# A change to a kernel

A Trainium2 kernel in raw Bass. Each change is traced through the code before it is run; then its result is given, and at the end why.

## The inputs

From the reference program:

~~~python
kernel_name = 'mk_metaformer_d2_conv_nchw256_c907f2'
~~~

The reference program's inputs, by name, type and shape:

~~~text
x: float32 [1, 256, 64, 64]
L0_conv_w_qkv: float32 [768, 256]
L0_conv_w_proj: float32 [256, 256]
L0_conv_temperature: float32 [8, 1, 1]
L0_ffn_router_w: float32 [8, 256]
L0_ffn_w1: float32 [8, 256, 256]
L0_ffn_b1: float32 [8, 256]
L0_ffn_w2: float32 [8, 256, 256]
L0_ffn_b2: float32 [8, 256]
L1_conv_theta_w: float32 [128, 256]
L1_conv_theta_b: float32 [128]
L1_conv_phi_w: float32 [128, 256]
L1_conv_phi_b: float32 [128]
L1_conv_g_w: float32 [128, 256]
L1_conv_g_b: float32 [128]
L1_conv_wz_w: float32 [256, 128]
L1_conv_wz_b: float32 [256]
L1_ffn_Wg: float32 [256, 8]
L1_ffn_bg: float32 [8]
L1_ffn_W1: float32 [8, 256, 1024]
L1_ffn_b1: float32 [8, 1024]
L1_ffn_W2: float32 [8, 1024, 256]
L1_ffn_b2: float32 [8, 256]
~~~

## The kernel

This version passes the check below. Parts that the changes do not touch are left out, as marked.

~~~python
from contextlib import ExitStack
import concourse.bass as bass
from concourse import mybir
F32 = mybir.dt.float32
F16 = mybir.dt.float16
BF16 = mybir.dt.bfloat16
I32 = mybir.dt.int32
ACT = mybir.ActivationFunctionType
ALU = mybir.AluOpType
AX = mybir.AxisListType
ds = bass.ds
P = 128
D = 256
KB = D // P
HW = 64
S = HW * HW
NT = S // P
# ... lines 18 to 24 left out
W_SCALE = 64.0
QK_SCALE = 64.0
# ... lines 27 to 29 left out
VN = 2 * DH + 1
V_LO = slice(0, DH)
V_HI = slice(DH, 2 * DH)
GROUP = 2
NGRP = NT // GROUP
CHUNK = 512
# ... lines 36 to 42 left out
def semaphore(nc, name):
    IN_USE.append(nc.alloc_semaphore(name))
    return IN_USE[-1]
# ... lines 46 to 54 left out
        def _(pool):
            pool.memset(ident32[:, :], 0.0).then_inc(ident_zero, 1)
            pool.memset(ident16[:, :], 0.0).then_inc(ident_zero, 1)
            pool.wait_ge(ident_zero, 2)
            for m in (ident32, ident16):
                pool.affine_select(out=m[:, :], in_=m[:, :], compare_op=ALU.not_equal, fill=1.0,
                                   base=0, pattern=[[-1, P]], channel_multiplier=1).then_inc(ident_done, 1)
            pool.wait_ge(ident_done, 2)
def make_qkv(nc, x_dram, w_dram, temp_dram, ident32, ident16, xc, wn, tau, qk, vs):
# ... lines 64 to 69 left out
    ctx = ExitStack()
    with ctx:
        sb = lambda name, shape, dt=F32: ctx.enter_context(nc.sbuf_tensor("qkv_" + name, shape, dt))
        ps = lambda name, shape: ctx.enter_context(nc.psum_tensor("qkv_" + name, shape, F32))
        sem = lambda name: semaphore(nc, "qkv_" + name)
# ... lines 75 to 88 left out
        pt = [ps(f"pt{u}", [P, 512]) for u in range(2)]
# ... lines 90 to 117 left out
        block = ctx.enter_context(nc.Block())
# ... lines 119 to 127 left out
        def _(sp):
            src = x_dram.rearrange("b (k p) h w -> p (b k) (h w)", p=P)
            sp.dma_start(wn[:, :, :], w_dram.rearrange("(m p) c -> p m c", p=P)).then_inc(w_in, 16)
            for g in range(NG):
                sp.dma_start(xc[:, :, chunk(g)], src[:, :, chunk(g)]).then_inc(x_in[g], 16)
            sp.dma_start(tau[:, :], temp_dram.rearrange("h a b -> (h a b)").partition_broadcast(P)).then_inc(t_in, 16)
# ... lines 134 to 258 left out
        def _(pool):
            def x_low(g):
                pool.wait_ge(xh_ready, g + 1)
                for k in range(KB):
                    last = pool.tensor_tensor(by_row(xl, g)[:, k], in_place(g)[:, k], by_row(xh, g)[:, k], ALU.subtract)
                last.then_inc(xl_ready, 1)
            def heads_low(g):
                for i in range(GT):
                    to = halves(g * GT + i)
                    pool.wait_ge(q_high, g * GT + i + 1)
                    pool.tensor_tensor(to[:, 1:3], by_kind(raw[g % 2][:, i, :]), to[:, 0:4:3], ALU.subtract
                                       ).then_inc(q_low, 1)
            pool.memset(vs[:, :, :, 2 * DH:VW], 1.0).then_inc(made, 1)
            for g in range(EARLY):
                x_low(g)
            for g in range(NG):
                if EARLY <= g + 3 < NG:
                    x_low(g + 3)
                heads_low(g)
            pool.wait_ge(made, 2)
            pool.wait_ge(q_low, NT)
        @block.tensor
        def _(pe):
            def turn(g):
                pe.wait_ge(xl_ready, g + 1)
                for n in range(g * GT // 2, (g + 1) * GT // 2):
                    if n >= 2:
                        pe.wait_ge(counted, 2 * (n - 1))
                    for t in (2 * n, 2 * n + 1):
                        for k in range(KB):
                            to = pt[n % 2][:, t % 2 * D + k * P:t % 2 * D + (k + 1) * P]
# ... lines 290 to 322 left out
def attention(nc, qk, vs, tau, ident16, aout, sorted_rows):
    ctx = ExitStack()
    with ctx:
        sb = lambda name, shape, dt: ctx.enter_context(nc.sbuf_tensor(name, shape, dt))
        ps = lambda name, shape, dt=F32: ctx.enter_context(nc.psum_tensor(name, shape, dt))
        sem = lambda name: semaphore(nc, name)
        GC = GROUP * CHUNK
# ... lines 330 to 348 left out
        turned = ps("turned", [P, GT, P], F16)
# ... lines 350 to 372 left out
        block = ctx.enter_context(nc.Block())
# ... lines 374 to 414 left out
        def _(act):
# ... lines 416 to 430 left out
            def step(c, u, more, before=True):
                for g in range(NGRP):
# ... lines 433 to 435 left out
                    act.activation(prob[g % PBUF][:, :], scores[g % 2][:, :], ACT.Exp,
                                   scale=1.0 / (QK_SCALE * QK_SCALE)).then_inc(prob_ready, 1)
# ... lines 438 to 533 left out
        def _(pe):
# ... lines 535 to 546 left out
            def times_v(c, g, u):
                pe.wait_ge(low_ready, c * NGRP + g + 1)
                for i in range(GROUP):
# ... lines 550 to 557 left out
                    for j in range(SPT):
                        cols = slice(i * CHUNK + j * P, i * CHUNK + (j + 1) * P)
                        to = outp[:, u, j * VN:(j + 1) * VN]
# ... lines 561 to 592 left out
E_N = 8
TOP = 2
ET = P
REGION = S
MAXT = (TOP * S + E_N * (ET - 1)) // ET
SROWS = E_N * REGION + P
NR = 4
RW = D + 1 + NR
SPARE = TOP * S
YROWS = SPARE + 2 * NR * P
BIG = 1e30
G = 8
NGR = NT // G
RING = 2 * G
def turn_and_split_weights(nc, name, weights, ident32):
    N = len(weights)
    ctx = ExitStack()
    with ctx:
        sb = lambda n, shape, dt: ctx.enter_context(nc.sbuf_tensor(name + n, shape, dt))
        wn = [sb(f"wn{i}", [P, rows // P, cols], F32) for i, (_, rows, cols, _, _) in enumerate(weights)]
        wt = [sb(f"wt{i}", [P, cols // P, rows], F32) for i, (_, rows, cols, _, _) in enumerate(weights)]
        pt = [ctx.enter_context(nc.psum_tensor(name + f"pt{i}", [P, 512], F32)) for i in range(N)]
        w_in = [semaphore(nc, name + f"w_in{i}") for i in range(N)]
        turned = semaphore(nc, name + "turned")
# ... lines 617 to 619 left out
        block = ctx.enter_context(nc.Block())
        @block.sync
        def _(sp):
            for i, (w_dram, _, _, _, _) in enumerate(weights):
                sp.dma_start(wn[i][:, :, :], w_dram.rearrange("(m p) c -> p m c", p=P)).then_inc(w_in[i], 16)
        @block.tensor
        def _(pe):
            for i, (_, rows, cols, _, _) in enumerate(weights):
                pe.wait_ge(w_in[i], 16)
                for k in range(cols // P):
                    for m in range(rows // P):
                        last = pe.transpose(pt[i][:, k * rows + m * P:k * rows + (m + 1) * P],
                                            wn[i][:, m, k * P:(k + 1) * P], ident32[:, :])
                last.then_inc(turned, 1)
        @block.vector
        def _(dve):
            for i, (_, rows, cols, _, _) in enumerate(weights):
                dve.wait_ge(turned, i + 1)
                dve.tensor_scalar(wt[i][:, :, :], pt[i][:, 0:rows * cols // P].rearrange("p (k r) -> p k r", r=rows),
                                  W_SCALE, None, ALU.mult).then_inc(scaled, 1)
            for i, (_, _, _, high, _) in enumerate(weights):
                dve.wait_ge(scaled, i + 1)
                dve.tensor_copy(high, wt[i][:, :, :]).then_inc(high_ready, 1)
            for i, (_, _, _, high, low) in enumerate(weights):
                dve.wait_ge(high_ready, i + 1)
                dve.tensor_tensor(low, wt[i][:, :, :], high, ALU.subtract).then_inc(low_ready, 1)
            dve.wait_ge(low_ready, N)
def project_attention(nc, x_dram, w_dram, aout, ident32, tok, stats):
    ctx = ExitStack()
    with ctx:
        sb = lambda name, shape, dt: ctx.enter_context(nc.sbuf_tensor(name, shape, dt))
        ps = lambda name, shape: ctx.enter_context(nc.psum_tensor(name, shape, F32))
        sem = lambda name: semaphore(nc, name)
# ... lines 653 to 667 left out
        summed = sem("pj_summed")
        block = ctx.enter_context(nc.Block())
# ... lines 670 to 672 left out
        def _(sp):
            src = x_dram.rearrange("b (k p) h w -> p (b k) (h w)", p=P)
            with sp.Fori(0, NG // 2) as it:
                for u in range(2):
                    sp.wait_ge(x_turned, (it * 2 + u + 1) * GT)
                    sp.dma_start(xg[u][:, :, :], src[:, :, ds((it * 2 + u) * GT * P, GT * P)]).then_inc(x_in[u], 16)
        @block.scalar
        def _(act):
            for q in range(AQ):
                c = slice(q * AC, (q + 1) * AC)
                act.activation(ah[:, :, c], aout[:, :, c], ACT.Copy).then_inc(ah_ready, 1)
            with act.Fori(0, NG // 2) as it:
                for u in range(2 * GT):
                    tile = it * (2 * GT) + u
                    act.wait_ge(x_turned, tile + 1 + 2 * GT)
                    act.sem_inc(x_going, 1)
                    act.activation(tok[:, ds(tile, 1), :].squeeze(1), px[u % 2][:, 0:D], ACT.Copy).then_inc(x_taken, 1)
        @block.vector
        def _(dve):
            for q in range(AQ):
                dve.wait_ge(ah_ready, q + 1)
                dve.tensor_tensor(al[:, :, q * AC:(q + 1) * AC], aout[:, :, q * AC:(q + 1) * AC],
                                  ah[:, :, q * AC:(q + 1) * AC], ALU.subtract).then_inc(al_ready, 1)
            dve.sem_inc(summed, 2)
            with dve.Fori(0, NG // 2) as it:
                for u in range(2 * GT):
                    tile = it * (2 * GT) + u
                    dve.wait_ge(x_taken, tile + 1)
                    dve.wait_ge(pe_ready, tile + 1)
                    t = tok[:, ds(tile, 1), :].squeeze(1)
                    dve.scalar_tensor_tensor(out=t, in0=pp[u % 2][:, 0:D], scalar=1.0 / W_SCALE, in1=t,
                                             op0=ALU.mult, op1=ALU.add).then_inc(summed, 1)
                    dve.wait_ge(summed, tile + 3)
                    dve.bn_stats(stats[:, ds(tile, 1), :].squeeze(1), t)
        @block.tensor
        def _(pe):
            pe.sem_inc(x_turned, 2 * GT)
            pe.wait_ge(al_ready, AQ)
            with pe.Fori(0, NG // 2) as it:
                for u in range(2):
                    pe.wait_ge(x_in[u], it * 16 + 16)
                    for t in range(GT):
                        i = u * GT + t
                        tile = it * (2 * GT) + i
                        pe.wait_ge(summed, tile + 1)
# ... lines 718 to 728 left out
def make_routing_constants(nc, below, ones, steps, first, tile_no, tok2, base):
    made = semaphore(nc, "rc_set")
    with nc.sbuf_tensor("rc_regions", [P, E_N], F32) as regions, nc.Block() as block:
        @block.gpsimd
        def _(pool):
            pool.memset(ones[:, :], 1.0).then_inc(made, 1)
            pool.iota(regions[:, :], pattern=[[REGION, E_N]], base=0, channel_multiplier=0,
                      allow_small_or_imprecise_dtypes=True).then_inc(made, 1)
            pool.wait_ge(made, 2)
            pool.affine_select(out=below[:, :], in_=ones[:, :], compare_op=ALU.is_gt, fill=0.0, base=0,
                               pattern=[[1, P]], channel_multiplier=-1).then_inc(made, 1)
            pool.affine_select(out=base[:, :], in_=regions[:, :], compare_op=ALU.is_ge, fill=0.0, base=0,
                               pattern=[[0, E_N]], channel_multiplier=-1).then_inc(made, 1)
            pool.iota(steps[:, :], pattern=[[ET, S // ET]], base=0, channel_multiplier=0,
                      allow_small_or_imprecise_dtypes=True).then_inc(made, 1)
            pool.iota(first[:, :], pattern=[[-1, E_N]], base=E_N, channel_multiplier=0,
                      allow_small_or_imprecise_dtypes=True).then_inc(made, 1)
            pool.iota(tile_no[:, :], pattern=[[1, MAXT]], base=0, channel_multiplier=0,
                      allow_small_or_imprecise_dtypes=True).then_inc(made, 1)
            pool.iota(tok2[:, :], pattern=[[TOP * P, NT]], base=0, channel_multiplier=TOP,
# ... lines 749 to 755 stand in the diff
    ctx = ExitStack()
    with ctx:
        sb = lambda n, shape, dt=F32: ctx.enter_context(nc.sbuf_tensor(name + n, shape, dt))
        ps = lambda n, shape, dt=F32: ctx.enter_context(nc.psum_tensor(name + n, shape, dt))
        sem = lambda n: semaphore(nc, name + n)
        A = [P, G, E_N]
# ... lines 762 to 774 left out
        tails = rows[:, :, D:RW]
# ... lines 776 to 797 left out
        pl = [ps(f"pl{u}", [P, G, 2 * E_N]) for u in range(2)]
        pr = ps("pr", [P, 512])
        pt = ps("pt", [P, 512])
        pb = ps("pb", [P, 512])
        gate_in = sem("gate_in")
        gate_step = sem("gate_step")
        eps_set = sem("eps_set")
# ... lines 805 to 810 stand in the diff
        hi_ready = sem("hi_ready")
        row_ready = sem("row_ready")
        kept = sem("kept")
        turned = sem("turned")
# ... lines 815 to 817 left out
        exped = sem("exped")
# ... lines 819 to 825 left out
        block = ctx.enter_context(nc.Block())
# ... lines 827 to 843 left out
        def _(sp):
            with nc.allow_non_contiguous_dma(reason="the gate's few weights"):
                src = gate_dram.rearrange("e (k p) -> p k e", p=P) if gate_by_expert else \
                    gate_dram.rearrange("(k p) e -> p k e", p=P)
                for k in range(KB):
                    sp.dma_start(gate[:, k, :], src[:, k, :]).then_inc(gate_in, 16)
            if gate_bias_dram is not None:
                sp.dma_start(bias[:, :], gate_bias_dram.partition_broadcast(P)).then_inc(gate_in, 16)
            sp.dma_start(b1n[:, :], b1_dram.rearrange("e (n p) -> (e n) p", p=P)).then_inc(b_in, 16)
            for i, (src, hi, lo, width) in enumerate(parts):
# ... lines 854 to 859 stand in the diff
            n = 0
            def link(ins):
                nonlocal n
                n += 1
                ins.then_inc(step, 1)
                dve.wait_ge(step, n)
                return n
            per_tile = lambda x: x.unsqueeze(2).broadcast_to(A)
            per_expert = lambda x: x[:, :].unsqueeze(1).broadcast_to(A)
            both = lambda x: x.unsqueeze(1).broadcast_to([P, TOP, G, E_N])
            def prepare(t):
                row = halves[:, t % RING, :]
                dve.wait_ge(xn_ready, t + 1)
                if t >= RING:
                    dve.wait_ge(sent[t % RING], 16 * TOP * (t // RING))
# ... lines 875 to 878 left out
                dve.tensor_tensor(row[:, D:2 * D], xn[t % NX][:, :], row[:, 0:D], ALU.subtract).then_inc(kept, 1)
            def low(i):
                src, hi, lo, width = parts[i]
# ... lines 882 to 890 left out
            def route(g):
                dve.wait_ge(multiplied, G * (g + 1))
# ... lines 893 to 897 left out
                if by_probs:
# ... lines 899 to 901 left out
                    dve.wait_ge(exped, g + 1)
# ... lines 903 to 909 left out
                marks[g, "mask"] = link(dve.tensor_tensor(mask[:, :, :], hot[:, 0, :, :], hot[:, 1, :, :], ALU.add))
                t0, s0 = g * G, g * G % RING
                w = [weights[i][:, t0:t0 + G] for i in range(TOP)]
                if by_probs:
                    link(dve.tensor_tensor(r[:, :], best[:, 0, :], best[:, 1, :], ALU.add))
                    link(dve.tensor_scalar(r[:, :], r[:, :], 1e-12, None, ALU.max))
                    link(dve.reciprocal(r[:, :], r[:, :]))
                    dve.tensor_tensor(w[0], best[:, 0, :], r[:, :], ALU.mult)
                    dve.tensor_tensor(w[1], best[:, 1, :], r[:, :], ALU.mult)
# ... lines 919 to 927 stand in the diff
                link(dve.tensor_reduce(place[:, :, :], prod[:, :, :, :], AX.X, ALU.add))
                if g >= 2:
# ... lines 930 to 940 stand in the diff
                OV = [P, E_N, S // ET]
                link(dve.tensor_tensor(over[:, :, :], cnt[:, :].unsqueeze(2).broadcast_to(OV),
                                       steps[:, :].unsqueeze(1).broadcast_to(OV), ALU.is_gt))
                link(dve.tensor_reduce(tiles[:, :], over[:, :, :], AX.X, ALU.add))
# ... lines 945 to 969 left out
            dve.reciprocal(rstd[:, :], sd[:, :]).then_inc(norm_step, 1)
# ... lines 971 to 973 left out
            dve.wait_ge(gate_in, 16 * (KB + (gate_bias_dram is not None)))
            dve.tensor_scalar(gate[:, :, :], gate[:, :, :], W_SCALE, None, ALU.mult).then_inc(gate_step, 1)
# ... lines 976 to 998 left out
        def _(act):
            def normed(t):
                if t >= NX:
                    act.wait_ge(kept, t - NX + 1)
                act.activation(xn[t % NX][:, :], tok[:, t, :], ACT.Identity, bias=shift[:, t:t + 1],
                               scale=rstd[:, t:t + 1]).then_inc(xn_ready, 1)
            def take(t):
                act.wait_ge(turned, t + 1)
                if t >= 2:
                    act.wait_ge(multiplied, t - 1)
                act.activation(xt[t % 2][:, :, :], px[t % 2][:, :, :], ACT.Copy).then_inc(xt_ready, 1)
# ... lines 1010 to 1012 left out
            def weigh(g):
# ... lines 1014 to 1016 left out
                else:
                    act.wait_ge(step, marks[g, "gap"])
                    act.activation(r[:, :], r[:, :], ACT.Exp, scale=1.0 / W_SCALE).then_inc(exped, 1)
# ... lines 1020 to 1039 left out
        def _(pe):
            def turn(t):
# ... lines 1042 to 1046 left out
                last.then_inc(turned, 1)
            def mult(t):
                pe.wait_ge(xt_ready, t + 1)
                if t % G == 0 and t >= 2 * G:
                    pe.wait_ge(slots_ready, t // G - 1)
# ... lines 1052 to 1055 left out
            def rank(g):
                pe.wait_ge(step, marks[g, "mask"])
                every = lambda x, k: x.unsqueeze(1).broadcast_to([P, k, E_N])
                to = lambda t: pr[:, t * E_N:G * E_N].rearrange("p (t e) -> p t e", e=E_N)
# ... lines 1060 to 1067 left out
            pe.transpose(pb[:, 0:E_N * NF], b1n[:, :], ident32[0:E_N * NF, 0:E_N * NF]).then_inc(b_turned, 1)
# ... lines 1069 to 1078 left out
            pe.matmul(pt[:, 0:E_N], ones[:, :], seen[NGR % 2][:, :], start=True, stop=True).then_inc(totalled, 1)
        @block.gpsimd
        def _(pool):
            for t in range(NT):
                pool.wait_ge(slots_ready, t // G + 1)
                for i in range(TOP):
                    to = bass.IndirectOffsetOnAxis(ap=slots[t // G % 2][:, i, t % G:t % G + 1], axis=0)
                    pool.indirect_dma_start(out=sorted_dram, out_offset=to, in_=rows[:, t % RING, :], in_offset=None
# ... lines 1087 to 1093 stand in the diff
    U = 2 * NR
    ctx = ExitStack()
    with ctx:
        sb = lambda n, shape, dt: ctx.enter_context(nc.sbuf_tensor(name + n, shape, dt))
# ... lines 1098 to 1104 stand in the diff
        w1c = [sb(f"w1c{u}", [P, 2, KB, F], F16) for u in range(2)]
        dest = [sb(f"dest{u}", [P, 1], I32) for u in range(U)]
        hf = [sb(f"hf{u}", [P, 2, ET], F32) for u in range(4)]
        hh = [sb(f"hh{u}", [P, NF, ET], F16) for u in range(2)]
        hl = [sb(f"hl{u}", [P, NF, ET], F16) for u in range(2)]
        yo = [sb(f"yo{u}", [P, D], F32) for u in range(NY)]
        px = [ps(f"px{u}", [P, 2 * KB, ET], F16) for u in range(2)]
        ph = [ps(f"ph{u}", [P, 512]) for u in range(4)]
        py = [ps(f"py{u}", [P, 512]) for u in range(2)]
        b2_in = sem("b2_in")
        x_in = [sem(f"x_in{u}") for u in range(NX)]
        turned = sem("turned")
        xt_ready = sem("xt_ready")
        aimed = sem("aimed")
        w1_ready = sem("w1_ready")
        h_ready = sem("h_ready")
        act_ready = sem("act_ready")
        hh_ready = sem("hh_ready")
        hl_ready = sem("hl_ready")
        y_ready = sem("y_ready")
# ... lines 1125 to 1130 stand in the diff
            for u in range(U):
                step(u, u, 0, U)
            with eng.Fori(0, BODY // U - 1) as it:
                for u in range(U):
                    step(it * U + (U + u), u, it + 1, U)
            for i in range(BODY, MAXT):
                step(i, i % U, i // U, MAXT - 1 - i)
        uses = lambda it, u, ring: it * (U // ring) + u // ring
# ... lines 1139 to 1144 left out
        def _(sp):
            reg = sp.alloc_register(name + "sp_row")
            def load(i, u):
                sp.wait_ge(turned, i + 1)
                sp.wait_ge(aimed, i + 1)
                sp.reg_load(reg, tile_row[0:1, ds(i, 1)])
                row = sp.snap(reg, min_val=0, max_val=E_N * REGION)
                sp.dma_start(xr[u % NX][:, :], sorted_dram[ds(row, P), :]).then_inc(x_in[u % NX], 16)
            def step(i, u, it, left):
                if left > NX - 2:
                    load(i + NX - 1, u + NX - 1)
            for i in range(NX - 1):
                load(i, i)
            pipelined(sp, step)
        @block.tensor
        def _(pe):
            reg = pe.alloc_register(name + "pe_expert")
            def turn(i, u, it):
                pe.wait_ge(x_in[u % NX], uses(it, u, NX) * 16 + 16)
# ... lines 1164 to 1166 left out
                last.then_inc(turned, 1)
            def first(i, u):
                pe.wait_ge(xt_ready, i + 3)
                pe.wait_ge(w1_ready, i + 1)
                for j in range(NQ):
# ... lines 1172 to 1177 left out
                                last = pe.matmul(ph[(u * NQ + j) % 4][:, h * ET:(h + 1) * ET],
                                                 w1c[u % 2][:, w, k, f * P:(f + 1) * P], xT[u % 2][:, x, :],
                                                 start=(k6 == 0), stop=(k6 == 3 * KB - 1))
                                k6 += 1
# ... lines 1182 to 1188 stand in the diff
                        pe.wait_ge(hl_ready, i * NQ + f // 2 + 5)
                    wh_e = w2h[:, ds(e, 1), f, :].squeeze(1)
                    pe.matmul(to, hh[u % 2][:, f, :], wh_e, start=(f == 0), stop=False)
                    pe.matmul(to, hl[u % 2][:, f, :], wh_e, start=False, stop=False)
                    last = pe.matmul(to, hh[u % 2][:, f, :], w2l[:, ds(e, 1), f, :].squeeze(1), start=False,
                                     stop=(f == NF - 1))
                last.then_inc(y_ready, 1)
# ... lines 1196 to 1201 left out
            pe.sem_inc(turned, NX)
# ... lines 1203 to 1207 left out
        def _(act):
            def take_x(i, u):
                act.wait_ge(turned, i + 1 + NX)
                act.activation(xT[u % 2][:, :, :], px[u % 2][:, :, :], ACT.Copy).then_inc(xt_ready, 1)
            def gelus(i, u):
                act.wait_ge(aimed, i + 1 + NX)
                for j in range(NQ):
                    b = (u * NQ + j) % 4
                    act.wait_ge(h_ready, i * NQ + j + 1)
                    act.wait_ge(hl_ready, i * NQ + j + 1)
                    for h in range(2):
                        f = 2 * j + h
# ... lines 1220 to 1233 stand in the diff
            gelus(0, 0)
            pipelined(act, step)
        @block.vector
        def _(dve):
            reg = dve.alloc_register(name + "dve_expert")
            y_reg = dve.alloc_register(name + "dve_y_expert")
            def aim(i, u, it):
                e = expert_of(dve, reg, i)
                if not isinstance(i, int) or i >= 2:
                    dve.wait_ge(h_ready, i * NQ - NQ)
                dve.tensor_copy(w1c[u % 2][:, :, :, :], w1[:, ds(e, 1)].squeeze(1)).then_inc(w1_ready, 1)
# ... lines 1245 to 1250 stand in the diff
            def halve(i, u):
                dve.wait_ge(y_ready, i + 1)
                for j in range(NQ + 1):
# ... lines 1254 to 1257 left out
                    if j:
                        k = j - 1
                        dve.wait_ge(hh_ready, i * NQ + k + 1)
                        dve.tensor_tensor(hl[u % 2][:, 2 * k:2 * k + 2, :], hf[(u * NQ + k) % 4][:, :, :],
                                          hh[u % 2][:, 2 * k:2 * k + 2, :], ALU.subtract).then_inc(hl_ready, 1)
            def rows_out(i, u, it):
# ... lines 1264 to 1269 stand in the diff
                                         ).then_inc(y_taken, 1)
            def step(i, u, it, left):
                if left > 1:
# ... lines 1273 to 1275 left out
                rows_out(i, u, it)
            dve.sem_inc(y_taken, 2)
            dve.sem_inc(y_ready, 2)
# ... lines 1279 to 1284 stand in the diff
            pipelined(dve, step)
        @block.gpsimd
        def _(pool):
# ... lines 1288 to 1360 stand in the diff
        sb2 = lambda n, shape, dt=F32: c2.enter_context(nc.sbuf_tensor(name + n, shape, dt))
        tile_expert = sb2("tile_expert", [P, MAXT], I32)
        tile_row = sb2("tile_row", [P, MAXT], I32)
        tile_code = sb2("tile_code", [P, MAXT])
        w1_halves = sb2("w1", [P, E_N, 2, KB, F], F16) if w1_split is None else w1_split
# ... lines 1366 to 1377 stand in the diff
R1 = S // C1
def layer1_start(nc, tok, shares, y_dram, theta_w, phi_w, g_w, wz_w, tb_dram, pb_dram, gb_dram, ident32, wh, wl,
                 qh, ql, kh, kl, gh, gl):
    NB = 3
# ... lines 1382 to 1384 left out
    PC = GT * R32
    ctx = ExitStack()
    with ctx:
        sb = lambda n, shape, dt=F32: ctx.enter_context(nc.sbuf_tensor("ls_" + n, shape, dt))
        ps = lambda n, shape: ctx.enter_context(nc.psum_tensor("ls_" + n, shape, F32))
        sem = lambda n: semaphore(nc, "ls_" + n)
        got = [sb(f"got{b}", [P, GT, TOP * D]) for b in range(NB)]
# ... lines 1392 to 1411 left out
        pt = [x[:, 0:KB * P].rearrange("p (k s) -> p k s", k=KB) for x in [ps(f"pt{i}", [P, 512]) for i in range(2)] + pw]
# ... lines 1413 to 1416 left out
        arrived = [sem(f"arrived{b}") for b in range(NB)]
# ... lines 1418 to 1421 left out
        added = sem("added")
# ... lines 1423 to 1427 left out
        turned = sem("turned")
# ... lines 1429 to 1439 left out
        block = ctx.enter_context(nc.Block())
        src = y_dram[0:TOP * S, :].rearrange("(t p c) d -> p t (c d)", p=P, c=TOP)
# ... lines 1442 to 1445 left out
        pair = lambda m: slice(m * 2 * PC, (m + 1) * 2 * PC)
# ... lines 1447 to 1449 left out
        def _(sp):
            for q in range(NG):
                if q >= NB:
                    sp.wait_ge(added, TOP * GT * (q - NB + 1))
                sp.dma_start(got[q % NB][:, :, :], src[:, q * GT:(q + 1) * GT, :]).then_inc(arrived[q % NB], 16)
        @block.scalar
        def _(act):
# ... lines 1457 to 1460 left out
            def normed(t):
                if t >= NXN:
                    act.wait_ge(turned, t - NXN + 1)
                act.activation(xn[t % NXN][:, :], tok[:, t, :], ACT.Identity, bias=shift[:, t:t + 1],
                               scale=rstd[:, t:t + 1]).then_inc(xn_ready, 1)
                act.activation(tok[:, t, :], tok[:, t, :], ACT.Identity, bias=shift[:, t:t + 1],
                               scale=rstd1[:, t:t + 1])
# ... lines 1468 to 1592 left out
        def _(pe):
# ... lines 1594 to 1600 left out
            def summed(to, pairs):
# ... lines 1602 to 1652 left out
def nonlocal_attention(nc, qh, ql, kh, kl, gh, gl, zw, zb_dram, ident32, tok, stats, w1_dram, w1):
    ctx = ExitStack()
    with ctx:
        sb = lambda n, shape, dt=F32: ctx.enter_context(nc.sbuf_tensor("na_" + n, shape, dt))
        ps = lambda n, shape: ctx.enter_context(nc.psum_tensor("na_" + n, shape, F32))
        sem = lambda n: semaphore(nc, "na_" + n)
# ... lines 1659 to 1677 left out
        turned = ps("turned", [P, M_KEYS])
# ... lines 1679 to 1692 left out
        added = sem("added")
        block = ctx.enter_context(nc.Block())
        U = 4
# ... lines 1696 to 1703 left out
        def _(pe):
            def scores(r, u):
# ... lines 1706 to 1708 left out
                for m in range(2):
                    c = slice(m * 512, (m + 1) * 512)
                    to = score[u % 2][:, c]
# ... lines 1712 to 1722 left out
            def times_g(r, u):
                pe.wait_ge(lo_ready, r + 2)
                pe.wait_ge(m3_step, r * 2 + 1)
                for m in range(MT):
                    c = slice(m * P, (m + 1) * P)
                    to = outp[:, 0:C1]
# ... lines 1729 to 1732 left out
            def project(r, u):
                pe.wait_ge(m3_ready, r + 5)
                pe.wait_ge(added, r + 1)
                to = proj[:, 0:D]
# ... lines 1737 to 1790 left out
        def _(dve):
# ... lines 1792 to 1803 left out
            def add(r, u):
# ... lines 1805 to 1819 left out
            dve.sem_inc(lo_ready, 1)
            dve.sem_inc(m3_step, 1)
            dve.sem_inc(added, 1)
# ... lines 1823 to 1830 left out
        def _(pool):
            def split(r, u):
                pool.wait_ge(m3_step, r * 2 + 3)
                pool.wait_ge(z_ready, r + 1)
                pool.sem_inc(pool_going, 1)
                pool.tensor_copy(m3h[u % 2][:, :], m3[u % 2][:, :]).then_inc(half_ready, 1)
                pool.wait_ge(half_ready, r + 1)
                pool.tensor_tensor(m3l[u % 2][:, :], m3[u % 2][:, :], m3h[u % 2][:, :], ALU.subtract).then_inc(m3_ready, 1)
            def weights_low(r, u, it):
                j, c = u // 2, slice(u % 2 * WF // 2, (u % 2 + 1) * WF // 2)
                pool.wait_ge(w_high, r + 1)
                pool.sem_inc(pool_going, 1)
                pool.tensor_tensor(w1[:, ds(it, 1), 1, j, c].squeeze(1), scaled[u % 2][:, :],
                                   w1[:, ds(it, 1), 0, j, c].squeeze(1), ALU.subtract).then_inc(w_split, 1)
            def bias(r):
                t = tok[:, ds(r, 1), :].squeeze(1)
                pool.tensor_tensor(t, t, zbias[:, :], ALU.add).then_inc(biased, 1)
# ... lines 1848 to 1853 left out
            pool.sem_inc(m3_ready, 4)
            pool.sem_inc(w_split, 2)
# ... lines 1856 to 1862 left out
        def _(sp):
            sp.dma_start(zbias[:, :], zb_dram.partition_broadcast(P)).then_inc(zb_in, 16)
            for e in range(E_N):
                for j in range(KB):
                    if e:
                        sp.wait_ge(w_high, 4 * (e - 1) + 2 * j + 2)
                    sp.dma_start(staged[j][:, :], w1_dram[e].rearrange("(k p) f -> p k f", p=P)[:, j, :]
                                 ).then_inc(w_in[j], 16)
def layer1_attention(nc, tok, shares, y_dram, stats, theta_w, theta_b, phi_w, phi_b, g_w, g_b, wz_w, wz_b, ident32,
                     w1_dram, w1):
    ctx = ExitStack()
    with ctx:
        sb = lambda name, shape, dt=F16: ctx.enter_context(nc.sbuf_tensor("l1_" + name, shape, dt))
        wh, wl = sb("wh", [P, 4, D]), sb("wl", [P, 4, D])
        qh, ql = sb("qh", [P, S]), sb("ql", [P, S])
        kh, kl = sb("kh", [P, M_KEYS]), sb("kl", [P, M_KEYS])
        gh, gl = sb("gh", [P, MT, C1]), sb("gl", [P, MT, C1])
        layer1_start(nc, tok, shares, y_dram, theta_w, phi_w, g_w, wz_w, theta_b, phi_b, g_b, ident32, wh, wl,
                     qh, ql, kh, kl, gh, gl)
        nonlocal_attention(nc, qh, ql, kh, kl, gh, gl, (wh[:, 3, :], wl[:, 3, :]), wz_b, ident32, tok, stats, w1_dram, w1)
def build(nc, x, w_qkv, w_proj, temperature, router_w, w1_0, b1_0, w2_0, b2_0, theta_w, theta_b, phi_w, phi_b,
          g_w, g_b, wz_w, wz_b, gate_w, gate_b, w1_1, b1_1, w2_1, b2_1, out):
# ... lines 1885 to 1890 stand in the diff
        ident32 = sb("ident32", [P, P], F32)
        ident16 = sb("ident16", [P, P], F16)
        below = sb("below", [P, P], F16)
        ones = sb("ones", [P, P], F16)
        steps = sb("steps", [P, S // ET], F32)
# ... lines 1896 to 1898 left out
        tok2 = sb("tok2", [P, NT], F32)
        base = sb("base", [P, E_N], F16)
        consts = (below, ones, steps, first, tile_no, tok2, base)
        make_identities(nc, ident32, ident16)
        make_routing_constants(nc, *consts)
        tok = sb("tok", [P, NT, D], F32)
        image = tok[:, :, :].rearrange("p t c -> p (t c)").rearrange("p (k s) -> p k s", k=KB)
        with ExitStack() as c2:
            sb2 = lambda name, shape, dt: c2.enter_context(nc.sbuf_tensor(name, shape, dt))
# ... lines 1908 to 1913 left out
            make_qkv(nc, x, w_qkv, temperature, ident32, ident16, image, wn, tau, qk, vs)
            attention(nc, qk, vs, tau, ident16, image, sorted_rows)
        project_attention(nc, x, w_proj, image, ident32, tok, stats)
        shares = [sb(f"share{i}", [P, NT], F32) for i in range(TOP)]
        moe(nc, "m0", tok, shares, None, D, True, router_w, True, None, w1_0, b1_0, w2_0, b2_0, sorted_rows[0], y_dram, ident16,
            ident32, consts, True, stats, None)
        clear_semaphores(nc)
# ... lines 1921 to 1927 stand in the diff
        'L1_conv_g_b', 'L1_conv_wz_w', 'L1_conv_wz_b', 'L1_ffn_Wg', 'L1_ffn_bg', 'L1_ffn_W1', 'L1_ffn_b1', 'L1_ffn_W2',
        'L1_ffn_b2']
_OUTS = [((1, D, HW, HW), 'float32')]
def kernel(**inputs):
# ... lines 1932 to 1946 left out
    got = tuple(r.results[0][f"out_{i}_dram"] for i in range(len(_OUTS)))
    return got[0]
~~~

## The check

Each version is built for the chip and then run in the instruction-level simulator with its race detector on. The run must end, and the outputs must be finite and agree with the reference within bounds. A version can fail by a data race, a semaphore race, a deadlock, NaN or inf, wrong values, a read of memory that it has not written, or a refusal by the build. The simulator fills memory that was never written with NaN and refuses most reads of bytes that still belong to an earlier tile. The race detector takes semaphore waits and drains, with what follows from them, as order. Queue order serves between TensorE's matmuls and transposes, except in the row-tile case below; on another engine it does not order a compute instruction's write after an earlier compute instruction's read, whatever the distance. It also counts as data races, when nothing orders them, two engines on one PSUM bank and 32-partition quadrant, reads included; two matmuls from different row tiles of one tiling mode into one bank and quadrant; and two Pool instructions in which different Q7 cores both read or both write the same 16 partitions, the cores being counted from each operand's start partition. A wait on an engine's compute instruction covers its earlier compute instructions. Most reads of SBUF or PSUM bytes last written under another tensor's name are refused, padding included.

## Change 1, to the kernel above

~~~diff
--- before.py
+++ after.py
@@ -749,7 +749,7 @@
                       allow_small_or_imprecise_dtypes=True).then_inc(made, 1)
             pool.wait_ge(made, 8)
 def dispatch(nc, name, tok, stats, F, by_probs, add_norm, gate_dram, gate_by_expert, gate_bias_dram, w1_dram, b1_dram,
-             w2_dram, w1, w2, b1t, consts, weights, tile_expert, tile_row, tile_code, sorted_dram, ident16, ident32):
+             w2_dram, w1, w2, b1t, consts, weights, tile_expert, tile_row, tile_code, sorted_dram, sums_dram, ident16, ident32):
     below, ones, steps, first, tile_no, tok2, base = consts
     NF = F // P
     NX = 4
@@ -805,6 +805,7 @@
         norm_step = sem("norm_step")
         rooted = sem("rooted")
         b_in = sem("b_in")
+        sums_begun = sem("sums_begun")
         b_turned = sem("b_turned")
         b_taken = sem("b_taken")
         xn_ready = sem("xn_ready")
@@ -854,6 +855,13 @@
                 if i >= 3:
                     sp.wait_ge(w_split, i - 2)
                 sp.dma_start(wide(i), src).then_inc(w_in[i % 3], 16)
+                if sums_dram is not None and i % 2 and i // 2 < NT // 4:
+                    t = slice(i // 2 * 4, i // 2 * 4 + 4)
+                    sp.dma_start(sums_dram[0:S, :].rearrange("(t p) d -> p t d", p=P)[:, t, :], tok[:, t, :]
+                                 ).then_inc(sums_begun, 16)
+            if sums_dram is not None:
+                sp.dma_start(sums_dram[SPARE:SPARE + P, :], tok[:, 0, :]).then_inc(sums_begun, 16)
+                sp.wait_ge(sums_begun, 16 * (NT // 4 + 1))
         marks = {}
         @block.vector
         def _(dve):
@@ -919,9 +927,19 @@
                 else:
                     marks[g, "gap"] = link(dve.tensor_tensor(r[:, :], best[:, 1, :], best[:, 0, :], ALU.subtract))
                 dve.tensor_copy(tails[:, s0:s0 + G, 0], code[:, 0, :])
-                dve.tensor_copy(tails[:, s0:s0 + G, 1:1 + NR], tok2[:, t0:t0 + G].unsqueeze(2).broadcast_to([P, G, NR]))
+                if sums_dram is None:
+                    dve.tensor_copy(tails[:, s0:s0 + G, 1:1 + NR],
+                                    tok2[:, t0:t0 + G].unsqueeze(2).broadcast_to([P, G, NR]))
+                else:
+                    dve.tensor_scalar(tails[:, s0:s0 + G, 1], tok2[:, t0:t0 + G], 1.0 / TOP, None, ALU.mult)
                 link(dve.tensor_reduce(more[:, :], mask[:, :, :].rearrange("p t e -> p e t"), AX.X, ALU.add))
                 marks[g, "seen"] = link(dve.tensor_tensor(seen[1 - g % 2][:, :], seen[g % 2][:, :], more[:, :], ALU.add))
+                if sums_dram is not None:
+                    dve.wait_ge(exped, g + 1)
+                    link(dve.tensor_scalar(w[0], r[:, :], 1.0, W_SCALE, ALU.add, ALU.mult))
+                    link(dve.reciprocal(w[0], w[0]))
+                    link(dve.tensor_tensor(tails[:, s0:s0 + G, 2], w[0], r[:, :], ALU.mult))
+                    link(dve.tensor_tensor(tails[:, s0:s0 + G, 3], w[0], tails[:, s0:s0 + G, 2], ALU.subtract))
                 dve.wait_ge(ranked, g + 1)
                 link(dve.tensor_tensor(prod[:, :, :, :], both(pr[:, 0:G * E_N].rearrange("p (t e) -> p t e", e=E_N)),
                                        hot[:, :, :, :], ALU.mult))
@@ -930,11 +948,6 @@
                     for t in range(t0 - RING, t0 - RING + G):
                         dve.wait_ge(sent[t % RING], 16 * TOP * (t // RING + 1))
                 dve.tensor_copy(slots[g % 2][:, :, :], place[:, :, :]).then_inc(slots_ready, 1)
-                if not by_probs:
-                    dve.wait_ge(exped, g + 1)
-                    link(dve.tensor_scalar(w[0], r[:, :], 1.0, None, ALU.add))
-                    link(dve.reciprocal(w[0], w[0]))
-                    link(dve.tensor_tensor(w[1], w[0], r[:, :], ALU.mult))
             def tables():
                 dve.wait_ge(totalled, 1)
                 link(dve.tensor_copy(cnt[:, :], pt[:, 0:E_N]))
@@ -1087,7 +1100,8 @@
                                             ).then_inc(sent[t % RING], 16)
             for s in range(RING):
                 pool.wait_ge(sent[s], 16 * TOP * (NT // RING))
-def experts(nc, name, F, w1, w2, b1t, b2_dram, sorted_dram, y_dram, tile_expert, tile_row, tile_code, ident16):
+def experts(nc, name, F, w1, w2, b1t, b2_dram, sorted_dram, y_dram, tile_expert, tile_row, tile_code, room,
+            ident16):
     NF = F // P
     NQ = NF // 2
     NX = NY = NR if NF < 4 else 2
@@ -1098,7 +1112,8 @@
         ps = lambda n, shape, dt=F32: ctx.enter_context(nc.psum_tensor(name + n, shape, dt))
         sem = lambda n: semaphore(nc, name + n)
         w2h, w2l = w2[:, 0], w2[:, 1]
-        b2t = sb("b2t", [P, E_N, D], F32)
+        summed = room is not None
+        b2t = room[:, 0:E_N, :] if summed else sb("b2t", [P, E_N, D], F32)
         xr = [sb(f"xr{u}", [P, RW], F32) for u in range(NX)]
         xT = [sb(f"xT{u}", [P, 2 * KB, ET], F16) for u in range(2)]
         b1c = [sb(f"b1c{u}", [P, NF], F32) for u in range(NR)]
@@ -1125,6 +1140,12 @@
         y_taken = sem("y_taken")
         y_out = [sem(f"y_out{u}") for u in range(NY)]
         sending = sem("sending")
+        b2_scaled = sem("b2_scaled")
+        is_first = [sb(f"is_first{u}", [P, 1], F32) for u in range(2)]
+        share = [sb(f"share{u}", [P, 1], F32) for u in range(U)]
+        shared = [sb(f"shared{u}", [P, D], F32) for u in range(2)] if summed else None
+        compared = sem("compared")
+        y_shared = sem("y_shared")
         block = ctx.enter_context(nc.Block())
         BODY = (MAXT - 3) // U * U
         def pipelined(eng, step):
@@ -1182,7 +1203,7 @@
                     last.then_inc(h_ready, 1)
             def second(i, u):
                 e = expert_of(pe, reg, i)
-                pe.wait_ge(y_taken, i + 1)
+                pe.wait_ge(y_shared if summed else y_taken, i + 1)
                 to = py[u % 2][:, 0:D]
                 for f in range(NF):
                     if f % 2 == 0:
@@ -1220,14 +1241,22 @@
                         last = act.activation(hf[b][:, h, :], ph[b][:, h * ET:(h + 1) * ET], ACT.Gelu,
                                               bias=b1c[u % NR][:, f:f + 1], scale=1.0 / W_SCALE)
                     last.then_inc(act_ready, 1)
+            def share_rows(i, u):
+                act.wait_ge(y_ready, i + 3)
+                act.wait_ge(y_taken, i + 1)
+                act.activation(shared[u % 2][:, :], py[u % 2][:, 0:D], ACT.Copy, scale=share[u % U][:, 0:1]
+                               ).then_inc(y_shared, 1)
             def step(i, u, it, left):
                 if left > 1:
                     take_x(i + 2, u + 2)
                 if left > 0:
                     gelus(i + 1, u + 1)
+                if summed:
+                    share_rows(i, u)
             act.dma_start(b2t[:, :, :].rearrange("p e d -> p (e d)"), b2_dram.rearrange("e d -> (e d)")
                           .partition_broadcast(P)).then_inc(b2_in, 16)
             act.sem_inc(act_ready, 4)
+            act.sem_inc(y_shared, 2)
             act.sem_inc(xt_ready, 2)
             take_x(0, 0)
             take_x(1, 1)
@@ -1245,6 +1274,13 @@
                 dve.wait_ge(x_in[u % NX], uses(it, u, NX) * 16 + 16)
                 tail = xr[u % NX][:, D:RW]
                 dve.tensor_copy(b1c[u % NR][:, :], b1t[:, ds(e, 1), :].squeeze(1))
+                if summed:
+                    dve.scalar_tensor_tensor(out=is_first[u % 2][:, :], in0=tail[:, 0:1], scalar=tile_code[:, ds(i, 1)],
+                                             in1=tail[:, 3:4], op0=ALU.is_equal, op1=ALU.mult).then_inc(compared, 1)
+                    dve.tensor_copy(dest[u % U][:, :], tail[:, 1:2])
+                    dve.wait_ge(compared, i + 1)
+                    dve.tensor_tensor(share[u % U][:, :], is_first[u % 2][:, :], tail[:, 2:3], ALU.add).then_inc(aimed, 1)
+                    return
                 dve.scalar_tensor_tensor(out=dest[u % U][:, :], in0=tail[:, 0:1], scalar=tile_code[:, ds(i, 1)],
                                          in1=tail[:, 1 + u % NY:2 + u % NY], op0=ALU.not_equal, op1=ALU.add
                                          ).then_inc(aimed, 1)
@@ -1264,6 +1300,12 @@
                 e = expert_of(dve, y_reg, i)
                 if not isinstance(i, int) or i >= NY:
                     dve.wait_ge(y_out[u % NY], uses(it, u, NY) * 16)
+                if summed:
+                    dve.wait_ge(y_shared, i + 3)
+                    dve.scalar_tensor_tensor(out=yo[u % NY][:, :], in0=b2t[:, ds(e, 1), :].squeeze(1),
+                                             scalar=share[u % U][:, 0:1], in1=shared[u % 2][:, :], op0=ALU.mult,
+                                             op1=ALU.add).then_inc(y_taken, 1)
+                    return
                 dve.wait_ge(y_ready, i + 3)
                 dve.scalar_tensor_tensor(out=yo[u % NY][:, :], in0=py[u % 2][:, 0:D], scalar=1.0 / W_SCALE,
                                          in1=b2t[:, ds(e, 1), :].squeeze(1), op0=ALU.mult, op1=ALU.add
@@ -1279,6 +1321,9 @@
             dve.sem_inc(hl_ready, 4)
             dve.sem_inc(aimed, NX)
             dve.wait_ge(b2_in, 16)
+            if summed:
+                dve.tensor_scalar(b2t[:, :, :], b2t[:, :, :], W_SCALE, None, ALU.mult).then_inc(b2_scaled, 1)
+                dve.wait_ge(b2_scaled, 1)
             aim(0, 0, 0)
             aim(1, 1, 0)
             halve(0, 0)
@@ -1288,73 +1333,68 @@
             def step(i, u, it, left):
                 pool.wait_ge(aimed, i + 1 + NX)
                 pool.wait_ge(y_taken, i + 3)
+                if summed and not (isinstance(i, int) and i == 0):
+                    last = (u - 1) % NY
+                    pool.wait_ge(y_out[last], uses(it, u - 1, NY) * 16 + 16)
                 pool.sem_inc(sending, 1)
                 to = bass.IndirectOffsetOnAxis(ap=dest[u % U][:, 0:1], axis=0)
-                pool.indirect_dma_start(out=y_dram, out_offset=to, in_=yo[u % NY][:, :], in_offset=None
-                                        ).then_inc(y_out[u % NY], 16)
+                pool.indirect_dma_start(out=y_dram, out_offset=to, in_=yo[u % NY][:, :], in_offset=None,
+                                        compute_op=ALU.add if summed else ALU.bypass).then_inc(y_out[u % NY], 16)
             pipelined(pool, step)
             for u in range(NY):
                 pool.wait_ge(y_out[u], 16 * ((MAXT - 1 - u) // NY + 1))
-def combine_experts(nc, name, tok, weights, y_dram, ident32, out_dram):
-    GC = 4
-    NB = 3
+def store_sums(nc, name, sums_dram, ident32, out_dram):
+    CUTS = (0, 1, 2, 4, 8, 12, 16, 20, 24, 28, 32)
     PAIRS = NT // 2
-    ctx = ExitStack()
-    with ctx:
-        got = [ctx.enter_context(nc.sbuf_tensor(name + f"got{b}", [P, GC, TOP * D], F32)) for b in range(NB)]
+    NB = 4
+    with ExitStack() as ctx:
+        got = ctx.enter_context(nc.sbuf_tensor(name + "got", [P, NT, D], F32))
         outc = ctx.enter_context(nc.sbuf_tensor(name + "outc", [P, KB, S], F32))
-        pt = [ctx.enter_context(nc.psum_tensor(name + f"pt{u}", [P, KB, 256], F32)) for u in range(2)]
-        arrived = [semaphore(nc, name + f"arrived{b}") for b in range(NB)]
-        added = semaphore(nc, name + "added")
+        pt = [ctx.enter_context(nc.psum_tensor(f"{name}pt{u}", [P, KB, 2 * P], F32)) for u in range(NB)]
+        arrived = [semaphore(nc, f"{name}arrived{q}") for q in range(len(CUTS) - 1)]
         turned = semaphore(nc, name + "turned")
-        taken = semaphore(nc, name + "taken")
+        taken = [semaphore(nc, f"{name}taken{u}") for u in range(2)]
         stored = semaphore(nc, name + "stored")
         block = ctx.enter_context(nc.Block())
-        src = y_dram[0:TOP * S, :].rearrange("(t p c) d -> p t (c d)", p=P, c=TOP)
-        def fetch(eng, q):
-            if q >= NB:
-                eng.wait_ge(added, TOP * GC * (q - NB + 1))
-            eng.dma_start(got[q % NB][:, :, :], src[:, q * GC:(q + 1) * GC, :]).then_inc(arrived[q % NB], 16)
-        @block.vector
-        def _(dve):
-            for t in range(NT):
-                if t % GC == 0:
-                    dve.wait_ge(arrived[t // GC % NB], 16 * (t // GC // NB + 1))
-                for c in range(TOP):
-                    if t or c:
-                        dve.wait_ge(added, TOP * t + c)
-                    dve.scalar_tensor_tensor(out=tok[:, t, :], in0=got[t // GC % NB][:, t % GC, c * D:(c + 1) * D],
-                                             scalar=weights[c][:, t:t + 1], in1=tok[:, t, :], op0=ALU.mult,
-                                             op1=ALU.add).then_inc(added, 1)
+        src = sums_dram[0:S, :].rearrange("(t p) d -> p t d", p=P)
+        dst = out_dram.rearrange("b (k p) h w -> p (b k) (h w)", p=P)
+        part_of = lambda t: next(q for q in range(len(CUTS) - 1) if t < CUTS[q + 1])
+        pair = lambda n: slice(n * 2 * P, (n + 1) * 2 * P)
+        @block.sync
+        def _(sp):
+            for q in range(len(CUTS) - 1):
+                t = slice(CUTS[q], CUTS[q + 1])
+                sp.dma_start(got[:, t, :], src[:, t, :]).then_inc(arrived[q], 16)
+            ENDS = (2, 4, 6, 8, 10, 12, 14, 15, 16)
+            for n0, n1 in zip((0,) + ENDS, ENDS):
+                sp.wait_ge(taken[0], (n1 + 1) // 2)
+                sp.wait_ge(taken[1], n1 // 2)
+                c = slice(n0 * 2 * P, n1 * 2 * P)
+                sp.dma_start(dst[:, :, c], outc[:, :, c]).then_inc(stored, 16)
+            sp.wait_ge(stored, 16 * len(ENDS))
         @block.tensor
         def _(pe):
             for n in range(PAIRS):
-                pe.wait_ge(added, 2 * TOP * (n + 1))
-                if n >= 2:
-                    pe.wait_ge(taken, n - 1)
+                for t in (2 * n, 2 * n + 1):
+                    if t == CUTS[part_of(t)]:
+                        pe.wait_ge(arrived[part_of(t)], 16)
+                if n >= NB:
+                    pe.wait_ge(taken[n % 2], (n - NB) // 2 + 1)
                 for k in range(KB):
                     for j in range(2):
-                        last = pe.transpose(pt[n % 2][:, k, j * P:(j + 1) * P], tok[:, 2 * n + j, k * P:(k + 1) * P],
+                        last = pe.transpose(pt[n % NB][:, k, j * P:(j + 1) * P], got[:, 2 * n + j, k * P:(k + 1) * P],
                                             ident32[:, :])
                 last.then_inc(turned, 1)
         @block.scalar
         def _(act):
-            for n in range(PAIRS):
+            for n in range(0, PAIRS, 2):
                 act.wait_ge(turned, n + 1)
-                act.activation(outc[:, :, n * 256:(n + 1) * 256], pt[n % 2][:, :, :], ACT.Copy).then_inc(taken, 1)
-        @block.sync
-        def _(sp):
-            Q = NT // GC
-            for q in range(NB):
-                fetch(sp, q)
-            dst = out_dram.rearrange("b (k p) h w -> p (b k) (h w)", p=P)
-            for q in range(Q):
-                if q + NB < Q:
-                    fetch(sp, q + NB)
-                sp.wait_ge(taken, (q + 1) * PAIRS // Q)
-                c = slice(q * S // Q, (q + 1) * S // Q)
-                sp.dma_start(dst[:, :, c], outc[:, :, c]).then_inc(stored, 16)
-            sp.wait_ge(stored, 16 * Q)
+                act.activation(outc[:, :, pair(n)], pt[n % NB][:, :, :], ACT.Copy).then_inc(taken[0], 1)
+        @block.vector
+        def _(dve):
+            for n in range(1, PAIRS, 2):
+                dve.wait_ge(turned, n + 1)
+                dve.tensor_copy(outc[:, :, pair(n)], pt[n % NB][:, :, :]).then_inc(taken[1], 1)
 def moe(nc, name, tok, weights, w1_split, F, by_probs, gate, gate_by_expert, gate_bias, w1, b1, w2, b2, sorted_dram, y_dram,
         ident16, ident32, consts, add_norm, stats, out_dram):
     with ExitStack() as c2:
@@ -1366,12 +1406,12 @@
         w2_halves = sb2("w2", [P, 2, E_N, F // P, D], F16)
         b1t = sb2("b1t", [P, E_N, F // P])
         dispatch(nc, name + "d", tok, stats, F, by_probs, add_norm, gate, gate_by_expert, gate_bias,
-                 w1 if w1_split is None else None, b1, w2, w1_halves, w2_halves, b1t, consts, weights, tile_expert, tile_row, tile_code, sorted_dram,
-                 ident16, ident32)
+                 w1 if w1_split is None else None, b1, w2, w1_halves, w2_halves, b1t, consts, weights, tile_expert,
+                 tile_row, tile_code, sorted_dram, y_dram if out_dram is not None else None, ident16, ident32)
         experts(nc, name + "e", F, w1_halves, w2_halves, b1t, b2, sorted_dram, y_dram, tile_expert, tile_row,
-                tile_code, ident16)
+                tile_code, tok if out_dram is not None else None, ident16)
     if out_dram is not None:
-        combine_experts(nc, name + "c", tok, weights, y_dram, ident32, out_dram)
+        store_sums(nc, name + "c", y_dram, ident32, out_dram)
 M_KEYS = S // 4
 MT = M_KEYS // P
 C1 = 128
@@ -1885,6 +1925,7 @@
     IN_USE.clear()
     sorted_rows = [nc.dram_tensor(f"sorted_rows{i}", (SROWS, RW), F32, kind="Internal").ap() for i in range(2)]
     y_dram = nc.dram_tensor("expert_rows", (YROWS, D), F32, kind="Internal").ap()
+    sums = nc.dram_tensor("token_sums", (SPARE + P, D), F32, kind="Internal").ap()
     ctx = ExitStack()
     with ctx:
         sb = lambda name, shape, dt: ctx.enter_context(nc.sbuf_tensor(name, shape, dt))
@@ -1921,7 +1962,7 @@
         m1w1 = sb("m1w1", [P, E_N, 2, KB, 4 * D], F16)
         layer1_attention(nc, tok, shares, y_dram, stats, theta_w, theta_b, phi_w, phi_b, g_w, g_b, wz_w, wz_b, ident32,
                          w1_1, m1w1)
-        moe(nc, "m1", tok, shares, m1w1, 4 * D, False, gate_w, False, gate_b, w1_1, b1_1, w2_1, b2_1, sorted_rows[1], y_dram, ident16,
+        moe(nc, "m1", tok, shares, m1w1, 4 * D, False, gate_w, False, gate_b, w1_1, b1_1, w2_1, b2_1, sorted_rows[1], sums, ident16,
             ident32, consts, False, stats, out)
 _INS = ['x', 'L0_conv_w_qkv', 'L0_conv_w_proj', 'L0_conv_temperature', 'L0_ffn_router_w', 'L0_ffn_w1', 'L0_ffn_b1',
         'L0_ffn_w2', 'L0_ffn_b2', 'L1_conv_theta_w', 'L1_conv_theta_b', 'L1_conv_phi_w', 'L1_conv_phi_b', 'L1_conv_g_w',
~~~

### Trace

1. The hunks in order.
- `dispatch` gains `sums_dram` and semaphore `sums_begun`.
- Its SP loop copies `tok[:, t, :]` to `sums_dram` beside the weight loads.
- `route` writes the `tails` columns differently when `sums_dram` is given, and its `exped` wait moves ahead of the `ranked` wait.
- `experts` takes `room` (which is `tok`) and places `b2t` there. It adds `is_first`, `share`, `shared`, `compared`, `y_shared`, `b2_scaled`.
- PE `second` waits on `y_shared`; ACT gains `share_rows`; DVE `aim` and `rows_out` get new branches; the Pool scatter accumulates and waits for the preceding scatter.
- `combine_experts` becomes `store_sums`, with four PSUM tiles.
- `build` adds `sums` of `SPARE + P` rows, and m1 uses it.

2. Initialising the sums. NT = 32, so `i // 2 < NT // 4` allows 8 copies of 4 tiles at i = 1, 3, ..., 15, plus one copy of the spare rows. The wait is 16*(8+1) = 144. It is met if `parts` has at least 16 entries. The list's length stands in lines left out, so this is not decided. The wait is for the full total of all copies on the semaphore. With `add_norm` False for m1, no printed line of dispatch writes `tok` during the copies.

3. The earlier `exped` wait. Could it deadlock? `weigh(g)` waits `step >= marks[g, "gap"]`, and that link is emitted before the new `dve.wait_ge(exped, g + 1)`. The by_probs path in the same builder waits `exped` before the mask, hence also before `slots_ready`. The ACT schedule therefore already had to serve `exped` before slots in m0, provided the left-out order is shared. The extra links shift the counts, but `marks` records real values of n. Closes on the printed lines.

4. The weight arithmetic. With r = exp(gap): `(r + 1) * W_SCALE`, reciprocal gives w0/64; times r gives w1/64 into column 2; the difference w0/64 - w1/64 goes into column 3. In `aim`, share = (code == tile_code) * column 3 + column 2. The first expert gets w0/64 and the second w1/64. `b2t` is scaled by 64, and `py` carries the factor 64. The product is right.

5. Columns of `tails`. D = 256, NR = 4, `RW = D + 1 + NR` = 261, and `tails = rows[:, :, D:RW]` has five columns, 0 to 4. Before the change, `tails[:, s0:s0 + G, 0]` took the code and `1:1 + NR` covered 1, 2, 3, 4. After it, for m1, the writes are:
- column 0 from `code`
- column 1 from `tok2[...]` times 1/TOP
- column 2 from w0 * r
- column 3 from the subtract

Who writes column 4? `prepare` writes `halves`, whose columns 0 to 2*D are the two f16 halves in the first 256 words. No printed line writes `tails[:, :, 4]` in this branch.

6. Is column 4 read? Yes: the Pool scatter takes `in_=rows[:, t % RING, :]`, the whole row, for every tile. For t = 0, slot 0, partition p, word 260 goes out to `sorted_dram`. The ring has RING = 16 slots and none of them gets that word in any trip, so the last tile (t = 31, slot 15) reads the same unwritten word. Could an earlier dispatch have filled it? m0's dispatch did write all five columns, but under another tensor's name, since `sb` prefixes the call's own name and this is a new allocation in m1. Other tensors of the layers between may own the bytes too. Such a read is refused whether the bytes are untouched or stale. A hidden memset of `rows` in the left-out lines would save it, but the passing code had no use for one, as every word was written before the scatter.

7. Correction of scope: the value in column 4 is used by no later arithmetic. `aim` reads only tail columns 0 to 3. The fault is therefore not NaN in a result but the read itself, in the scatter of m1's dispatch and ahead of everything in m1's experts.

8. The accumulate chain. NF = 8, so NY = 2 and U = 8. At i = 1, u = 1: last = 0, uses(0, 0, 2) = 0, wait y_out[0] >= 16. At i = 8, u = 0, it = 1: last = 1, uses = 1*4 + (-1 // 2) = 3, wait y_out[1] >= 64. Scatters 1, 3, 5, 7 give exactly 64. Final tiles use i // U and i % U alike. The Trainium skill demands a semaphore between accumulates on the same bytes, and issuing them from GpSimd is the required path. A token occurs once per expert, so real indices within one DMA are unique. Closes.

9. Padding rows. Their column 1 comes from the prefill of `sorted_rows`, in left-out lines of `attention`. Index SPARE + p fits `SPARE + P` rows; a prefill with step 2 would leave the tensor. Not decidable here.

10. `shared` and `py`. `share_rows(i)` waits `y_ready >= i + 3` (seed 2) and `y_taken >= i + 1` (seed 2), meaning rows_out(i - 2) finished. PE `second(i)` waits `y_shared >= i + 1` (seed 2), meaning py[u % 2] of i - 2 was read. DVE waits `y_shared >= i + 3`. At i = 0 the values are 3, 1, 1, 3: no cycle. `is_first[u % 2]` is rewritten by aim(i + 2), while the wait in aim(i + 1) on `compared >= i + 2` covers the earlier DVE read of it. Closes.

11. `b2t` in `tok`. The ACT DMA overwrites tok tiles 0 to 7 after dispatch's `sums_begun` wait and block end. The bytes keep the name `tok`. DVE scales after `b2_in`. Closes.

12. `store_sums`. Each `pt` is [P, 2, 256] fp32, 2 KiB, one bank; four banks. At n = 4, PE waits taken[0] >= 1; at n = 5, taken[1] >= 1. For ENDS = 15, taken[0] >= 8 and taken[1] >= 7, which is right for 8 even and 7 odd pairs. ACT and DVE use different banks. Closes.

13. Weighing: steps 2 and 9 rest on unseen lines. Step 6 follows from printed lines on every schedule: the row scatter reads word 260 of each ring slot, which the new branch no longer writes. The forecast is a refused read of unwritten or foreign bytes in m1's dispatch.

Verdict before the run: it reads memory that it has not written, or goes out of bounds (chance of passing: 11 in 100).

### Result

The version read memory that it had not written, or went out of bounds.

~~~text
RuntimeError: Attempt to read data for sbuf tensor m1drows (id: 245) accessed memory that's potentially conflicting with
  - ls_xl1 (line 1428, 
~~~

## Trying a fix

Steps 5 and 6 found it: `m1drows` (id 245) is the row ring whose column 4 stays unwritten. The conflicting `ls_xl1` previously held those bytes; line 1428, where the message is cut, is `layer1_start`'s `sb` lambda in the failing version. All five tail columns need a write.

~~~diff
--- before.py
+++ after.py
@@ -932,5 +932,7 @@
                                     tok2[:, t0:t0 + G].unsqueeze(2).broadcast_to([P, G, NR]))
                 else:
-                    dve.tensor_scalar(tails[:, s0:s0 + G, 1], tok2[:, t0:t0 + G], 1.0 / TOP, None, ALU.mult)
+                    dve.tensor_scalar(tails[:, s0:s0 + G, 1:1 + NR],
+                                      tok2[:, t0:t0 + G].unsqueeze(2).broadcast_to([P, G, NR]),
+                                      1.0 / TOP, None, ALU.mult)
                 link(dve.tensor_reduce(more[:, :], mask[:, :, :].rearrange("p t e -> p e t"), AX.X, ALU.add))
                 marks[g, "seen"] = link(dve.tensor_tensor(seen[1 - g % 2][:, :], seen[g % 2][:, :], more[:, :], ALU.add))
~~~

Columns 1 to 4 receive the token number before `slots_ready`, so the scatter reads written words. The later writes to columns 2 and 3 follow completed `link` waits, so their order holds. No count or space changes. The remaining risk is the hidden prefill of padding rows: an index beyond `SPARE + P` would now show as a second fault. The left-out length of `parts` is another risk. Chance of passing: 71 in 100.

The patched version passed the check.

The run confirms that the write to column 4 clears the refusal and that neither risk named in the forecast, both resting on left-out lines, appeared; it does not cover a chip, where the patched version was not run. The results stay the same and only the check is quieted, since nothing printed uses the new value. No overlap and no part of the change is given up.

## Why change 1 failed

The check refuses most reads of SBUF or PSUM bytes last written under another tensor's name, padding included; the rule comes from the check's text. Before the change, the single copy into `1:1 + NR` filled the word.

On a chip the scatter would carry stale bytes to `sorted_dram`. In the summed branch `aim` reads only tail columns 0 to 3, so in the printed code nothing uses them. Only the checker objects.

The trace in hindsight. The trace's forecast was right. Steps 5 and 6 decided it, and both hold: the five tail columns were counted against the four writes, and the whole-row scatter was found to read the fifth. Steps 2 and 9 rested openly on left-out lines (the length of `parts`, the prefill of `sorted_rows`), and step 3 closed with a proviso about the left-out ACT order. The patched version keeps those lines and passed, so in the simulator they did no harm there.

To carry over. When a change narrows what is written into a row that a later DMA sends whole, count the row's columns against every remaining write, including columns that nobody uses afterwards.
